# A change to a kernel

A Trainium2 kernel in raw Bass. Each change is traced through the code before it is run; then its result is given, and at the end why.

## The inputs

From the reference program:

~~~python
kernel_name = 'mk_seq_postln_d4_jaxref_r8_9b6edc'
~~~

The reference program's inputs, by name, type and shape:

~~~text
L0_attn_hidden_states: float32 [2, 512, 512]
L0_attn_w_qkv: float32 [768, 512]
L0_attn_b_qkv: float32 [768]
L0_attn_w_dense: float32 [512, 512]
L0_attn_b_dense: float32 [512]
L0_ffn_Wq: float32 [64, 512]
L0_ffn_Wr: float32 [48, 64]
L0_ffn_aux_keys: float32 [128, 64]
L0_ffn_aux_values: float32 [128, 512]
L0_ffn_Wvd: float32 [32, 512]
L0_ffn_Wvu: float32 [512, 32]
L0_ffn_Wu1: float32 [128, 512]
L0_ffn_bu1: float32 [128]
L0_ffn_Wu2: float32 [1, 128]
L0_ffn_bu2: float32 [1]
L0_ffn_gate_w1: float32 []
L0_ffn_gate_bias: float32 []
L0_ffn_log_rel: float32 [128]
L1_attn_Wq: float32 [4096, 512]
L1_attn_Wk: float32 [1024, 512]
L1_attn_Wv: float32 [1024, 512]
L1_attn_Wo: float32 [512, 4096]
L1_ffn_Wg: float32 [1376, 512]
L1_ffn_Wu: float32 [1376, 512]
L1_ffn_Wd: float32 [512, 1376]
L1_ffn_ag: float32 [1376]
L1_ffn_au: float32 [1376]
L1_ffn_ad: float32 [512]
L2_attn_Wq: float32 [512, 512]
L2_attn_bq: float32 [512]
L2_attn_Wk: float32 [512, 512]
L2_attn_bk: float32 [512]
L2_attn_Wv: float32 [512, 512]
L2_attn_bv: float32 [512]
L2_attn_Wo: float32 [512, 512]
L2_attn_bo: float32 [512]
L2_ffn_gate_w: float32 [8, 512]
L2_ffn_base_w: float32 [512, 512]
L2_ffn_base_b: float32 [512]
L2_ffn_lora_A: float32 [8, 16, 512]
L2_ffn_lora_B: float32 [8, 512, 16]
L3_attn_wq: float32 [512, 512]
L3_attn_wk: float32 [512, 128]
L3_attn_wv: float32 [512, 128]
L3_attn_wo: float32 [512, 512]
L3_ffn_w1q: float32 [1376, 128]
L3_ffn_a1: float32 [2, 512]
L3_ffn_b1: float32 [1376, 2]
L3_ffn_w3q: float32 [1376, 128]
L3_ffn_a3: float32 [2, 512]
L3_ffn_b3: float32 [1376, 2]
L3_ffn_w2q: float32 [512, 344]
L3_ffn_a2: float32 [2, 1376]
L3_ffn_b2: float32 [512, 2]
~~~

## The kernel

This version passes the check below. Parts that the changes do not touch are left out, as marked.

~~~python
from contextlib import ExitStack
import numpy as np
import concourse.bass as bass
from concourse import mybir
F32 = mybir.dt.float32
BF16 = mybir.dt.bfloat16
F32R = mybir.dt.float32r
U32 = mybir.dt.uint32
ALU = mybir.AluOpType
ACT = mybir.ActivationFunctionType
AX = mybir.AxisListType
P = 128
NB = 2
T = 512
NT = T // P
D = 512
NC = D // P
EPS = 1e-5
MASKED = -1e30
TAKEN = -3e38
NH, HD = 32, 16
GROUPS = 8
SR = 6 * HD
MR = 3
# ... lines 25 to 32 left out
    def __init__(self, sem, name, per=0):
        self.sem, self.name, self.per, self.total = sem, name, per, 0
    def at(self, n):
        return Signal.batch * self.per + n
# ... lines 37 to 41 left out
    def __init__(self, both):
        self.both = both
# ... lines 44 to 46 left out
    def __init__(self, whole, before):
        self.whole, self.sem, self.before = whole, whole.sem, before
    def at(self, n):
        return self.before + n
class Steps:
    def __init__(self, eng, sig):
        self.eng, self.sig, self.n = eng, sig, 0
    def done(self, ins):
        self.n += 1
        ins.then_inc(self.sig.sem, 1)
        return self.n
    def wait(self, n=None):
        self.eng.wait_ge(self.sig.sem, self.n if n is None else n)
    def link(self, ins):
        self.done(ins)
        self.wait()
def build(nc, d, out):
# ... lines 64 to 68 left out
    def sb(name, shape, dt=F32, where=None):
        return (where or ctx).enter_context(nc.sbuf_tensor(name, shape, dt))
    with ctx:
        PS = ctx.enter_context(nc.psum_tensor("PS", [P, 8, 512], F32))
        XBB = sb("XBB", [P, NB, NT, D])
        XTT = sb("XTT", [P, NB, NC, T])
        XB, XT = PerBatch(XBB), PerBatch(XTT)
        ident_masks = sb("ident_masks", [P, 3, P])
        ident_masks_b = sb("ident_masks_b", [P, 3, P], BF16)
        ident = ident_masks[:, 0]
# ... lines 79 to 81 left out
        ones = sb("ones", [P, P])
        halfneg = sb("halfneg", [P, 1])
        S = sb("S", [P, 2, D])
# ... lines 85 to 88 left out
        LV = sb("LV", [P, NB * NT])
        VST = sb("VST", [P, NB * NT, 6])
        VV = sb("VV", [P, NB * NT, 2])
        iota8 = sb("iota8", [P, 8])
# ... lines 93 to 99 left out
        WC = sb("WC", [P, 4640])
        S_const = sig("const_loaded")
        S_w0, S_w0o, S_w2, S_w3 = sig("w0_loaded"), sig("w0o_loaded"), sig("w2_loaded"), sig("w3_loaded")
        S_f0, S_b2, S_f2, S_f3 = sig("f0_w_loaded"), sig("b2_loaded"), sig("f2_w_loaded"), sig("f3_w_loaded")
# ... lines 104 to 117 left out
            def tensor(self, pe):
                pass
            def scalar(self, act):
                pass
            def vector(self, dve, st):
                pass
            def gpsimd(self, pool):
                pass
        TAIL = "y_ready var_ready rstd_ready x_ready xt_psum_ready xt_ready".split()
# ... lines 127 to 134 stand in the diff
                if not y_tile:
                    n["y_ready"] = 0
                if last:
                    n["xt_psum_ready"] = n["xt_ready"] = 0
                self.s_y, self.s_v, self.s_r, self.s_x, self.s_tp, self.s_t = [
                    s_tail[k].claim(n[k]) for k in TAIL]
            def y_bank(self, t):
                return t if self.banks else t % 2
            def t_bank(self, t):
                return (4 if self.banks else 2) + t % 2
            def turn(self, pe, u, ps):
                pe.wait_ge(self.s_x.sem, self.s_x.at(u + 1))
                for c in range(NC):
                    x = pe.transpose(ps[:, c * P:(c + 1) * P], self.XB[:, u, c * P:(c + 1) * P], ident[:, :])
                x.then_inc(self.s_tp.sem, 1)
            def tensor(self, pe):
                for t in range(NT + 2):
                    if t < NT and self.y:
                        if t >= 2 and not self.banks:
                            pe.wait_ge(self.s_v.sem, self.s_v.at(t - 1))
                        self.y(pe, t, PS[:, self.y_bank(t), :]).then_inc(self.s_y.sem, 1)
                    if t >= 2 and not self.last:
# ... lines 157 to 166 stand in the diff
                    else:
                        dve.wait_ge(self.y_done[0].sem, self.y_done[0].at(self.y_done[1]))
                    if self.biased:
                        dve.wait_ge(self.biased.sem, self.biased.at(NT * self.b + t + 1))
                    if self.mul is not None:
                        st.link(dve.tensor_tensor(src, y, self.mul, ALU.mult))
                        y = src
                    st.link(dve.scalar_tensor_tensor(src, self.XB[:, t, :], self.times, y, ALU.mult, ALU.add))
                    if self.add_t is not None:
                        st.link(dve.tensor_tensor(src, src, self.add_t, ALU.add))
# ... lines 177 to 180 left out
                dve.tensor_scalar(ve[:, t % 2, :], mv[:, t % 2, 1:2], EPS, None, ALU.add)\
                   .then_inc(self.s_v.sem, 1)
            def finish(self, dve, u):
                dve.wait_ge(self.s_r.sem, self.s_r.at(u + 1))
                src = S[:, u % 2, :] if self.y or self.y_done else self.XB[:, u, :]
                dve.tensor_scalar(self.XB[:, u, :], src, mv[:, u % 2, 0:1], rstd[:, u % 2, :],
                                  ALU.subtract, ALU.mult).then_inc(self.s_x.sem, 1)
            def vector(self, dve, st):
                for t in range(NT + 1):
                    if t < NT:
                        self.mean(dve, st, t, PS[:, self.y_bank(t), :] if self.y else
                                  PS[:, 4 + t, :] if self.y_done else None)
                    if t >= 1:
                        self.finish(dve, t - 1)
# ... lines 195 to 202 stand in the diff
                for t in range(NT):
                    self.root(pool, t)
            def take(self, act, t, ps):
                act.wait_ge(self.s_tp.sem, self.s_tp.at(t + 1))
                act.copy(self.XT[:, :, t * P:(t + 1) * P], ps.rearrange("p (c q) -> p c q", c=NC))\
                   .then_inc(self.s_t.sem, 1)
            def scalar(self, act):
                for t in range(0 if self.last else NT):
                    self.take(act, t, PS[:, self.t_bank(t), :])
# ... lines 212 to 235 left out
        s_lv, s_lvd = sig("variance_ready"), sig("logvar_ready")
        def variances(dve, st, b):
            for t in range(NT):
                st.done(dve.bn_stats(VST[:, NT * b + t, :], XBB[:, b, t, :]))
            st.wait()
            for t in range(NT):
                dve.bn_aggr(VV[:, NT * b + t, :], VST[:, NT * b + t, :]).then_inc(s_lv.sem, 1)
        A16 = ExitStack()
        KQ = sb("KQ", [P, 48, T], BF16, A16)
# ... lines 245 to 268 left out
        class Attention16(Stage):
            def __init__(self, W, Wo, nkv, scale, loaded, cols=None, vbias=None, rope=False, bo=None,
# ... lines 271 to 297 left out
                self.tails = [Tail(b, self.y_tile, banks=True, biased=self.on["biased"] if bo is not None else None)
                              for b in range(NB)]
# ... lines 300 to 388 left out
                    pe.wait_ge(on["exp_ready"].sem, on["exp_ready"].at(n - 1))
# ... lines 390 to 447 left out
            def y_tile(self, pe, t, ps):
                return self.out_part(pe, 1, t, NC - 1, t)
# ... lines 450 to 542 left out
                pe.wait_ge(on["exp_ready"].sem, on["exp_ready"].at(10 * last))
# ... lines 544 to 687 left out
            def low(self, pool, m):
                on = self.on
                pool.wait_ge(on["mid_ready"].sem, on["mid_ready"].at(m + 1))
                pool.tensor_tensor(LOW[:, m % 3, :], REST[:, m % 2, :], MID[:, m % 3, :], ALU.subtract)\
                    .then_inc(s16["lo_ready"].sem, 1)
# ... lines 693 to 709 left out
                pool.wait_ge(on["exp_ready"].sem, on["exp_ready"].at(n + 1))
# ... lines 711 to 763 left out
                            .then_inc(s16["biased"].sem, 1)
# ... lines 765 to 799 left out
                   .then_inc(s16["exp_ready"].sem, 1)
# ... lines 801 to 872 left out
            def load_rows(self, sp, m):
# ... lines 874 to 883 left out
                rows = s16["rows%d_loaded" % (m % 3)]
# ... lines 885 to 889 left out
                sp.dma_start(KQ[r * HD:(r + 1) * HD, a:a + 8, :], LOW[:, m % 3, :]).then_inc(rows.sem, 16)
            def high_rows(self, eng, m):
# ... lines 892 to 895 left out
                rows = s16["rows%d_loaded" % (m % 3)]
                eng.wait_ge(on["hi_ready"].sem, on["hi_ready"].at(m + 1))
                for r in (0, 1, 2) if kind == "q" else (2, 3, 4):
                    eng.dma_start(KQ[r * HD:(r + 1) * HD, a:a + 8, :], HI[:, m % 3, :]).then_inc(rows.sem, 16)
            def sync(self, sp, prefetch):
                on = self.on
                n = 24 if self.wide else 16
                ones = KQ[SR:SR + MR, self.slots:self.slots + n, :].bitcast(F32)
                sp.dma_start(ones, d["c_ones"][:, 0:n * T // 2]).then_inc(s16["ones_loaded"].sem, 16)
# ... lines 905 to 912 left out
                for G in range(1, NB * GROUPS):
# ... lines 914 to 917 left out
                        self.load_rows(sp, self.late[G - self.lag])
# ... lines 919 to 936 stand in the diff
            av_psum=1, av_ready=1, p_psum=1, p_ready=1, r_psum=1, learned_psum=1, logvar_psum=1,
            masked_ready=1, exp_ready=1, learned=1, gate_arg=1, gate=1, weights_ready=1,
            wT_psum=1, wT_ready=1).items()}
        c0 = WC[:, :]
        f0_Wq = c0[:, 0:256].rearrange("p (c n) -> p c n", c=NC)
        f0_Wu1 = c0[:, 256:768].rearrange("p (c n) -> p c n", c=NC)
# ... lines 943 to 946 left out
        f0_keysT = c0[0:64, 1520:1648]
        f0_WvuT = c0[0:32, 1648:2160]
# ... lines 949 to 1078 stand in the diff
            "exp recip norm pT_psum pT pv oT_hi oT y added").split()}
        s1_tab = sig("l1_tab_loaded")
        s1_xh, s1_xl = sig("l1_x_hi"), sig("l1_x_lo")
# ... lines 1082 to 1087 left out
        class Attention1(Stage):
            b = 0
            def __init__(self):
                self.tails = [Tail(b) for b in range(NB)]
            def project(self, pe, p):
                u, j = divmod(p, 5)
                g, b = divmod(u, NB)
                if b == 0 and j in (0, 2):
                    k = "a" if j == 0 else "b"
                    pe.wait_ge(s1[k + "_hi"].sem, g + 1)
# ... lines 1098 to 1108 stand in the diff
                                      start=(c == 0 and i == 0), stop=(c == NC - 1 and i == 2))
                    if c == NC - 1:
# ... lines 1111 to 1120 left out
            def scores(self, pe, n, i):
# ... lines 1122 to 1125 left out
                if m >= 2:
                    pe.wait_ge(s1["exp"].sem, m - 1)
# ... lines 1128 to 1236 left out
                dve.wait_ge(s1["exp"].sem, 4 * n + i + 1)
                dve.reciprocal(RCP[:, n % 2, i:i + 1], SM[:, n % 2, i:i + 1]).then_inc(s1["recip"].sem, 1)
            def vector(self, dve, st):
# ... lines 1240 to 1266 left out
                last = self.tails[0]
# ... lines 1268 to 1288 left out
            def high(self, act, g, which):
                if which == "a":
# ... lines 1291 to 1293 left out
                    act.copy(A1H[:, :, :], A1[:, :, 0:256]).then_inc(s1["a_hi"].sem, 1)
                elif which == "b":
# ... lines 1296 to 1298 left out
                    act.copy(B1H[:, :, :], B1).then_inc(s1["b_hi"].sem, 1)
                else:
                    act.wait_ge(s1["wo_loaded"].sem, 16 * (g + 1))
                    if g:
                        act.wait_ge(s1["y"].sem, 4 * NB * g)
                    act.copy(Wo1H[:, :, :], Wo1).then_inc(s1["wo_hi"].sem, 1)
# ... lines 1305 to 1322 stand in the diff
                if (b, h) == (0, 2):
                    return g, "wo"
# ... lines 1325 to 1328 left out
            def scalar(self, act):
                self.x_high(act, 1)
                for n in range(GQ * NU):
                    if self.parts(n):
                        self.high(act, *self.parts(n))
                    for i in range(NT):
# ... lines 1335 to 1340 left out
                        act.activation(PR[:, n % 2, at:at + w], PS[:, 2 + i % 2, 0:w],
                                       ACT.Exp, bias=NX[:, n % 2, i:i + 1],
                                       accum_out=SM[:, n % 2, i:i + 1]).then_inc(s1["exp"].sem, 1)
# ... lines 1344 to 1363 left out
            def low(self, pool, g, which):
# ... lines 1365 to 1422 left out
        RING = 4
# ... lines 1424 to 1431 left out
        WH = sb("WH", [P, RING, 1536], F32R, F1)
        WL = sb("WL", [P, RING, 1536], F32R, F1)
# ... lines 1434 to 1443 left out
        class Ffn1(Stage):
            def __init__(self, b):
                self.b, self.tail = b, Tail(b, y_done=(f1["down"], M1), mul=AD[:, :])
            def tensor(self, pe):
                for m in range(M1 + 1):
# ... lines 1449 to 1466 left out
                    if m >= 1:
                        k = m - 1
                        high, low = WH[:, k % RING, 1024:1536], WL[:, k % RING, 1024:1536]
                        pe.wait_ge(f1["h_lo"].sem, f1["h_lo"].at(k + 1))
                        for t in range(NT):
                            rows = slice(t * P, (t + 1) * P)
# ... lines 1473 to 1477 left out
            def high(self, act, m):
                act.wait_ge(f1[f"w{m % RING}"].sem, f1[f"w{m % RING}"].at(16 * (m // RING + 1)))
                if m >= RING:
                    act.wait_ge(f1["down"].sem, f1["down"].at(m - RING + 1))
                act.copy(WH[:, m % RING, :], f1w[m % RING]).then_inc(f1["w_hi"].sem, 1)
# ... lines 1483 to 1499 left out
            def vector(self, dve, st):
# ... lines 1501 to 1507 left out
                for m in range(M1):
# ... lines 1509 to 1512 left out
                    dve.tensor_tensor(HL[:, m % 2, :], H1[:, m % 2, :], HH[:, m % 2, :].bitcast(F32),
                                      ALU.subtract).then_inc(f1["h_lo"].sem, 1)
                self.tail.vector(dve, st)
            def gpsimd(self, pool):
                for m in range(M1):
                    pool.wait_ge(f1["w_hi"].sem, f1["w_hi"].at(m + 1))
                    w = f1w[m % RING]
                    pool.tensor_tensor(WL[:, m % RING, :], w, WH[:, m % RING, :].bitcast(F32), ALU.subtract)\
                        .then_inc(f1["w_lo"].sem, 1)
                self.tail.gpsimd(pool)
            def load(self, sp, m):
                sp.dma_start(f1w[m % RING], d["f1_w"][m]).then_inc(f1[f"w{m % RING}"].sem, 16)
            def sync(self, sp):
# ... lines 1526 to 1536 left out
                for m in range(RING, M1):
                    sp.wait_ge(f1["w_lo"].sem, f1["w_lo"].at(m - RING + 1))
                    self.load(sp, m)
                    if m in (4, 5, 6, 7) and self.b == 0:
# ... lines 1541 to 1554 stand in the diff
        f2_base = WC[:, 0:2048].rearrange("p (c n) -> p c n", c=NC)
        f2_ga = WC[:, 2048:2592].rearrange("p (c n) -> p c n", c=NC)
# ... lines 1557 to 1623 stand in the diff
        Z = sb("Z", [LR, T], F32R, F3)
# ... lines 1625 to 1640 left out
        class Ffn3(Stage):
            def __init__(self, b):
                self.b, self.tail = b, Tail(b, self.y_tile, last=True)
            def y_tile(self, pe, t, ps):
                for k in range(3):
                    pe.matmul(ps, HS[:, k, t * P:(t + 1) * P], f3_w2[:, k, :], start=(k == 0), stop=False)
                return pe.matmul(ps, Z2[:, t * P:(t + 1) * P], B2[:, :], start=False, stop=True)
# ... lines 1648 to 1686 left out
            def vector(self, dve, st):
                if self.b == 0:
                    low = slice(64, 96)
# ... lines 1690 to 1698 left out
                low = slice(32, 64)
# ... lines 1700 to 1712 left out
            def gpsimd(self, pool):
                if self.b == 0:
                    low, up = slice(64, 96), slice(M3 * P, 2 * M3 * P)
                    pool.wait_ge(f3_b_hi.sem, 2)
                    pool.tensor_tensor(BP[low, up], f3_b[low, up], BP[low, up].bitcast(F32), ALU.subtract)\
                        .then_inc(f3_b_lo.sem, 1)
                self.tail.gpsimd(pool)
# ... lines 1720 to 1730 left out
        def load0(eng):
            eng.wait_ge(S_w0.sem, 16)
            eng.wait_ge(S_xT[0].sem, 16)
        def bias0(eng):
            eng.wait_ge(S_w0o.sem, 16 * 3)
        def load2(eng):
            eng.wait_ge(S_w2.sem, 16 * 4)
        def bias2(eng):
            eng.wait_ge(S_b2.sem, 16 * 2)
        def load3(eng):
            eng.wait_ge(S_w3.sem, 16 * 3)
        def prefetch0(sp, k):
            if k == 0:
                sp.dma_start(WC[:, 0:2293], d["f0_w"]).then_inc(S_f0.sem, 16)
                sp.wait_ge(a0.on["rest_ready"].sem, a0.on["rest_ready"].at(NB * 5))
                a1.first(sp)
        def prefetch2(sp, k):
# ... lines 1748 to 1751 left out
            else:
                at = slice((0, 2048, 4096)[k - 1], (2048, 4096, 5120)[k - 1])
                sp.dma_start(WA[:, at], d["w3"][:, at]).then_inc(S_w3.sem, 16)
        def prefetch3(sp, k):
            at = slice(1248 * k, 1248 * (k + 1))
            sp.dma_start(WB[:, at], d["f3_w"][:, at]).then_inc(S_f3.sem, 16)
# ... lines 1758 to 1768 stand in the diff
        block = ctx.enter_context(nc.Block())
# ... lines 1770 to 1787 left out
        def _(dve):
            dve.memset(ones[:, :], 1.0).then_inc(start.sem, 1)
# ... lines 1790 to 1808 left out
        def _(sp):
            def until(stage):
                sp.wait_ge(S_bar.sem, 4 * (stages.index(stage) + 1))
            sp.dma_start(XTT[:, 0], d["xT"][0]).then_inc(S_xT[0].sem, 16)
# ... lines 1813 to 1818 left out
            sp.dma_start(XTT[:, 1], d["xT"][1]).then_inc(S_xT[1].sem, 16)
# ... lines 1820 to 1831 left out
            until(a1)
# ... lines 1833 to 1835 left out
            f1s[1].sync(sp)
# ... lines 1837 to 1843 stand in the diff
            sp.dma_start(A2[:, :, :], d["f3_a2"]).then_inc(f3_a2_loaded.sem, 16)
            for b in range(NB):
                until(f3s[b])
# ... lines 1847 to 1853 left out
def tables():
# ... lines 1855 to 1865 left out
    rows = lambda a, b: np.repeat(np.concatenate([a, b], 1).T, 8, axis=0)
# ... lines 1867 to 1882 left out
def layout(i):
# ... lines 1884 to 1910 left out
    bc = lambda v: np.tile(v.reshape(1, -1), (P, 1))
# ... lines 1912 to 1980 left out
~~~

## The check

Each version is built for the chip and then run in the instruction-level simulator with its race detector on. The run must end, and the outputs must be finite and agree with the reference within bounds. A version can fail by a data race, a semaphore race, a deadlock, NaN or inf, wrong values, a read of memory that it has not written, or a refusal by the build. The simulator fills memory that was never written with NaN and refuses most reads of bytes that still belong to an earlier tile.

## Change 1, to the kernel above

~~~diff
--- before.py
+++ after.py
@@ -127,8 +127,9 @@
         s_tail = {k: sig("tail_" + k) for k in TAIL}
         class Tail(Stage):
             def __init__(self, b, y_tile=None, y_done=None, mul=None, add=None, times=1.0,
-                         last=False, banks=False, biased=None):
+                         last=False, banks=False, biased=None, after=None):
                 self.times, self.banks, self.b, self.biased = times, banks, b, biased
+                self.before = after
                 self.XB, self.XT = XBB[:, b], XTT[:, b]
                 self.y, self.y_done, self.mul, self.add_t, self.last = y_tile, y_done, mul, add, last
                 n = dict.fromkeys(TAIL, NT)
@@ -157,10 +158,14 @@
                         if t >= 4:
                             pe.wait_ge(self.s_t.sem, self.s_t.at(t - 3))
                         self.turn(pe, t - 2, PS[:, self.t_bank(t), :])
+            def slot_free(self, eng, t):
+                if t >= 2:
+                    eng.wait_ge(self.s_x.sem, self.s_x.at(t - 1))
+                elif self.before:
+                    eng.wait_ge(self.before.s_x.sem, self.before.s_x.at(NT - 1 + t))
             def mean(self, dve, st, t, y):
                 src = S[:, t % 2, :]
-                if t >= 2:
-                    dve.wait_ge(self.s_x.sem, self.s_x.at(t - 1))
+                self.slot_free(dve, t)
                 if y is not None:
                     if self.y:
                         dve.wait_ge(self.s_y.sem, self.s_y.at(t + 1))
@@ -195,8 +200,7 @@
                 dve.wait_ge(self.s_x.sem, self.s_x.at(NT))
             def root(self, pool, t):
                 pool.wait_ge(self.s_v.sem, self.s_v.at(t + 1))
-                if t >= 2:
-                    pool.wait_ge(self.s_x.sem, self.s_x.at(t - 1))
+                self.slot_free(pool, t)
                 pool.tensor_tensor(rstd[:, t % 2, :], ve[:, t % 2, :], halfneg[:, :], ALU.pow)\
                     .then_inc(self.s_r.sem, 1)
             def gpsimd(self, pool):
@@ -919,18 +923,18 @@
                     if G >= 12:
                         prefetch(sp, G - 12)
         F0 = ExitStack()
-        QF = sb("QF", [64, T], F32, F0)
-        GEL = sb("GEL", [P, T], F32, F0)
+        QF = sb("QF", [64, NB, T], F32, F0)
+        GEL = sb("GEL", [P, NB, T], F32, F0)
         RKT = sb("RKT", [48, P], F32, F0)
         G = sb("G", [64, 2 * P], F32, F0)
         AVT = sb("AVT", [32, P], F32, F0)
         PT0 = sb("PT0", [P, D], F32, F0)
-        RS = sb("RS", [P, NT, 2 * P], F32, F0)
-        MRP = sb("MRP", [P, NT, P], F32, F0)
+        RS = sb("RS", [P, NB, NT, 2 * P], F32, F0)
+        MRP = sb("MRP", [P, NB, NT, P], F32, F0)
         M8 = sb("M8", [P, NT, 8], F32, F0)
-        EX = sb("EX", [P, NT, P], F32, F0)
-        W0T = sb("W0T", [P, T], F32, F0)
-        GA = sb("GA", [P, 12, NT], F32, F0)
+        EX = sb("EX", [P, NB, NT, P], F32, F0)
+        W0T = sb("W0T", [P, NB, T], F32, F0)
+        GA = sb("GA", [P, 12, NB * NT], F32, F0)
         F0.close()
         f0 = {k: sig("f0_" + k, n) for k, n in dict(
             q_psum=1, q_ready=1, u_psum=1, gelu_ready=1, rk_psum=1, rk_ready=1, g_psum=1, g_ready=1,
@@ -949,130 +953,180 @@
         f0_lr = c0[:, 2160:2288]
         f0_bu1, f0_Wu2, f0_bu2, f0_gw, f0_gb = [c0[:, 2288 + i:2289 + i] for i in range(5)]
         class Ffn0(Stage):
-            def __init__(self, b):
-                self.b, self.tail = b, Tail(b, self.y_tile, times=2.0)
-            def y_tile(self, pe, t, ps):
-                return pe.matmul(ps, W0T[:, t * P:(t + 1) * P], PT0[:, :], start=True, stop=True)
+            b = 0
+            def __init__(self):
+                one = Tail(0, self.y_tile, times=2.0)
+                self.tails = [one, Tail(1, self.y_tile, times=2.0, after=one)]
+            def y_tile(self, pe, b, t):
+                return pe.matmul(self.y_bank(b, t), W0T[:, b, t * P:(t + 1) * P], PT0[:, :], start=True, stop=True)
+            def y_bank(self, b, t):
+                return PS[:, (4, 0)[b] + t % 2, :]
+            def x_bank(self, b, t):
+                return PS[:, (6, 2)[b] + t % 2, :]
+            def routes(self, b):
+                return PS[:, 4:6, :] if b == 0 else PS[:, 0:2, :]
             def tensor(self, pe):
                 pe.wait_ge(S_f0.sem, 16)
                 def mms(ps, pairs, s):
                     for i, (a, b) in enumerate(pairs):
                         x = pe.matmul(ps, a, b, start=(i == 0), stop=(i == len(pairs) - 1))
                     x.then_inc(f0[s].sem, 1)
-                mms(PS[0:64, 0, :], [(f0_Wq[:, c, :], XT[:, c, :]) for c in range(NC)], "q_psum")
-                mms(PS[:, 1, :], [(f0_Wu1[:, c, :], XT[:, c, :]) for c in range(NC)], "u_psum")
                 mms(PS[0:48, 2, 0:P], [(f0_WrT, f0_keysT)], "rk_psum")
                 mms(PS[0:32, 3, 0:P], [(f0_Wvd[:, c, :], f0_avT[:, c, :]) for c in range(NC)], "av_psum")
-                pe.wait_ge(f0["rk_ready"].sem, f0["rk_ready"].at(1))
+                mms(PS[0:64, 0, :], [(f0_Wq[:, c, :], XTT[:, 0, c, :]) for c in range(NC)], "q_psum")
+                pe.wait_ge(f0["rk_ready"].sem, 1)
                 mms(PS[0:64, 2, 0:P], [(f0_Wr, RKT[:, :])], "g_psum")
-                pe.wait_ge(f0["av_ready"].sem, f0["av_ready"].at(1))
+                pe.wait_ge(f0["av_ready"].sem, 1)
                 mms(PS[:, 3, :], [(AVT[:, :], f0_WvuT)], "p_psum")
-                pe.wait_ge(f0["g_ready"].sem, f0["g_ready"].at(1))
-                pe.wait_ge(f0["q_ready"].sem, f0["q_ready"].at(1))
+                for b in range(NB):
+                    if b:
+                        mms(PS[0:64, 6, :], [(f0_Wq[:, c, :], XTT[:, 1, c, :]) for c in range(NC)], "q_psum")
+                    mms(PS[:, 7 if b else 1, :], [(f0_Wu1[:, c, :], XTT[:, b, c, :]) for c in range(NC)], "u_psum")
+                    pe.wait_ge(f0["g_ready"].sem, 1)
+                    pe.wait_ge(f0["q_ready"].sem, b + 1)
+                    if b:
+                        pe.wait_ge(f0["gelu_ready"].sem, 1)
+                    for t in range(NT):
+                        x = pe.matmul(self.routes(b)[:, t // 2, 256 * (t % 2):256 * (t % 2) + 256],
+                                      QF[:, b, t * P:(t + 1) * P], G[:, :], start=True, stop=True)
+                    x.then_inc(f0["r_psum"].sem, 1)
+                for b in range(NB):
+                    pe.wait_ge(f0["gelu_ready"].sem, b + 1)
+                    for t in range(NT):
+                        x = pe.matmul(PS[:, 6, 4 * b + t:4 * b + t + 1], GEL[:, b, t * P:(t + 1) * P], f0_Wu2,
+                                      start=True, stop=True)
+                x.then_inc(f0["learned_psum"].sem, 1)
+                pe.wait_ge(s_lvd.sem, 1)
+                mms(PS[:, 2, 256:256 + NB * NT], [(ones[:, :], LV[:, :])], "logvar_psum")
+                self.turn_weights(pe, 0)
+                pe.wait_ge(f0["wT_ready"].sem, 1)
+                for n in range(NB * NT + 2):
+                    if n < NB * NT:
+                        b, t = divmod(n, NT)
+                        if n == NT:
+                            pe.wait_ge(f0["wT_ready"].sem, 2)
+                        if t >= 2:
+                            pe.wait_ge(self.tails[b].s_v.sem, self.tails[b].s_v.at(t - 1))
+                        self.y_tile(pe, b, t).then_inc(self.tails[b].s_y.sem, 1)
+                    if n == 1:
+                        self.turn_weights(pe, 1)
+                    if n >= 2:
+                        b, t = divmod(n - 2, NT)
+                        if t >= 2:
+                            pe.wait_ge(self.tails[b].s_t.sem, self.tails[b].s_t.at(t - 1))
+                        self.tails[b].turn(pe, t, self.x_bank(b, t))
+            def turn_weights(self, pe, b):
+                pe.wait_ge(f0["weights_ready"].sem, b + 1)
+                if b:
+                    pe.wait_ge(f0["wT_ready"].sem, 1)
+                else:
+                    pe.wait_ge(f0["p_ready"].sem, 1)
                 for t in range(NT):
-                    x = pe.matmul(PS[:, 4 + t // 2, 256 * (t % 2):256 * (t % 2) + 256],
-                                  QF[:, t * P:(t + 1) * P], G[:, :], start=True, stop=True)
-                x.then_inc(f0["r_psum"].sem, 1)
-                pe.wait_ge(f0["gelu_ready"].sem, f0["gelu_ready"].at(1))
+                    x = pe.transpose(PS[:, 3, t * P:(t + 1) * P], EX[:, b, t, :], ident[:, :])
+                x.then_inc(f0["wT_psum"].sem, 1)
+            def scalar(self, act):
+                act.wait_ge(s_lv.sem, NB * NT)
+                act.activation(LV[:, :], VV[:, :, 1], ACT.Ln, bias=1.0).then_inc(s_lvd.sem, 1)
+                for b in range(NB):
+                    act.wait_ge(f0["u_psum"].sem, b + 1)
+                    act.activation(GEL[:, b, :], PS[:, 7 if b else 1, :], ACT.Gelu_apprx_tanh, bias=f0_bu1)\
+                       .then_inc(f0["gelu_ready"].sem, 1)
+                for b in range(NB):
+                    act.wait_ge(f0["masked_ready"].sem, b + 1)
+                    act.activation(EX[:, b], MRP[:, b], ACT.Exp).then_inc(f0["exp_ready"].sem, 1)
+                    if b == 0:
+                        a1.high(act, 0, "a")
+                        a1.high(act, 0, "b")
+                act.wait_ge(f0["learned_psum"].sem, 1)
+                act.activation(GA[:, 3, :], PS[:, 6, 0:NB * NT], ACT.Sigmoid, bias=f0_bu2)\
+                   .then_inc(f0["learned"].sem, 1)
+                act.wait_ge(f0["gate_arg"].sem, 1)
+                act.activation(GA[:, 7, :], GA[:, 5, :], ACT.Sigmoid).then_inc(f0["gate"].sem, 1)
+                for b in range(NB):
+                    act.wait_ge(f0["wT_psum"].sem, b + 1)
+                    act.copy(W0T[:, b, :], PS[:, 3, :]).then_inc(f0["wT_ready"].sem, 1)
+                for b in range(NB):
+                    for t in range(NT):
+                        self.tails[b].take(act, t, self.x_bank(b, t))
+                    if b == 0:
+                        a1.x_high(act, 0)
+            def gpsimd(self, pool):
+                a1.low(pool, 0, "a")
+                self.tails[0].gpsimd(pool)
                 for t in range(NT):
-                    x = pe.matmul(PS[:, 6, t:t + 1], GEL[:, t * P:(t + 1) * P], f0_Wu2,
-                                  start=True, stop=True)
-                x.then_inc(f0["learned_psum"].sem, 1)
-                if self.b == 0:
-                    pe.wait_ge(s_lvd.sem, 1)
-                    mms(PS[:, 7, 0:NB * NT], [(ones[:, :], LV[:, :])], "logvar_psum")
-                pe.wait_ge(f0["weights_ready"].sem, f0["weights_ready"].at(1))
-                for t in range(NT):
-                    x = pe.transpose(PS[:, 4, t * P:(t + 1) * P], EX[:, t, :], ident[:, :])
-                x.then_inc(f0["wT_psum"].sem, 1)
-                pe.wait_ge(f0["wT_ready"].sem, f0["wT_ready"].at(1))
-                pe.wait_ge(f0["p_ready"].sem, f0["p_ready"].at(1))
-                self.tail.tensor(pe)
-            def scalar(self, act):
-                act.wait_ge(f0["u_psum"].sem, f0["u_psum"].at(1))
-                act.activation(GEL[:, :], PS[:, 1, :], ACT.Gelu_apprx_tanh, bias=f0_bu1)\
-                   .then_inc(f0["gelu_ready"].sem, 1)
-                if self.b == 0:
-                    act.wait_ge(s_lv.sem, NB * NT)
-                    act.activation(LV[:, :], VV[:, :, 1], ACT.Ln, bias=1.0).then_inc(s_lvd.sem, 1)
-                else:
-                    a1.early_scalar(act)
-                act.wait_ge(f0["masked_ready"].sem, f0["masked_ready"].at(1))
-                act.activation(EX[:, :, :], MRP[:, :, :], ACT.Exp).then_inc(f0["exp_ready"].sem, 1)
-                act.wait_ge(f0["learned_psum"].sem, f0["learned_psum"].at(1))
-                act.activation(GA[:, 3, :], PS[:, 6, 0:NT], ACT.Sigmoid, bias=f0_bu2)\
-                   .then_inc(f0["learned"].sem, 1)
-                act.wait_ge(f0["gate_arg"].sem, f0["gate_arg"].at(1))
-                act.activation(GA[:, 7, :], GA[:, 5, :], ACT.Sigmoid).then_inc(f0["gate"].sem, 1)
-                act.wait_ge(f0["wT_psum"].sem, f0["wT_psum"].at(1))
-                act.copy(W0T[:, :], PS[:, 4, :]).then_inc(f0["wT_ready"].sem, 1)
-                self.tail.scalar(act)
-            def gpsimd(self, pool):
-                if self.b == NB - 1:
-                    a1.early_gpsimd(pool)
-                self.tail.gpsimd(pool)
-            def vector(self, dve, st):
-                dve.wait_ge(S_f0.sem, 16)
-                dve.wait_ge(f0["rk_psum"].sem, f0["rk_psum"].at(1))
-                dve.tensor_copy(RKT[:, :], PS[0:48, 2, 0:P]).then_inc(f0["rk_ready"].sem, 1)
-                dve.wait_ge(f0["av_psum"].sem, f0["av_psum"].at(1))
-                dve.tensor_copy(AVT[:, :], PS[0:32, 3, 0:P]).then_inc(f0["av_ready"].sem, 1)
-                dve.wait_ge(f0["q_psum"].sem, f0["q_psum"].at(1))
-                dve.tensor_copy(QF[:, :], PS[0:64, 0, :]).then_inc(f0["q_ready"].sem, 1)
-                dve.wait_ge(f0["g_psum"].sem, f0["g_psum"].at(1))
-                st.done(dve.tensor_scalar(G[:, 0:P], PS[0:64, 2, 0:P], 1.0 / np.sqrt(48.0), None, ALU.mult))
-                dve.tensor_scalar(G[:, P:2 * P], f0_keysT, 0.125, None, ALU.mult)\
-                   .then_inc(f0["g_ready"].sem, 1)
-                dve.wait_ge(f0["p_psum"].sem, f0["p_psum"].at(1))
-                dve.tensor_copy(PT0[:, :], PS[:, 3, :]).then_inc(f0["p_ready"].sem, 1)
-                if self.b == 0:
-                    variances(dve, st, NB - 1)
-                dve.wait_ge(f0["r_psum"].sem, f0["r_psum"].at(1))
-                rps = PS[:, 4:6, :].rearrange("p a (s h n) -> p (a s) h n", s=2, h=2)
-                rs = RS[:, :, :].rearrange("p t (h n) -> p t h n", h=2)
+                    self.tails[1].root(pool, t)
+                    if t == 2:
+                        a1.x_low(pool, 0, (0,))
+                a1.x_low(pool, 0, (1, 2, 3))
+            def choose(self, dve, st, b):
+                dve.wait_ge(f0["r_psum"].sem, b + 1)
+                rps = self.routes(b).rearrange("p a (s h n) -> p (a s) h n", s=2, h=2)
+                rs = RS[:, b].rearrange("p t (h n) -> p t h n", h=2)
                 for h in range(2):
                     st.done(dve.tensor_tensor(rs[:, :, h, :], rps[:, :, h, :],
                                               f0_lr.unsqueeze(1).to_broadcast([P, NT, P]), ALU.add))
                 st.wait()
                 for t in range(NT):
-                    st.done(dve.max(M8[:, t, :], RS[:, t, 0:P]))
+                    st.done(dve.max(M8[:, t, :], RS[:, b, t, 0:P]))
                 st.wait()
                 for t in range(NT):
-                    st.done(dve.match_replace(MRP[:, t, :], M8[:, t, :], RS[:, t, 0:P], TAKEN))
+                    st.done(dve.match_replace(MRP[:, b, t, :], M8[:, t, :], RS[:, b, t, 0:P], TAKEN))
                 st.wait()
-                st.link(dve.tensor_scalar(MRP[:, :, :], MRP[:, :, :], TAKEN, 1.0, ALU.is_equal, ALU.subtract))
-                st.link(dve.scalar_tensor_tensor(MRP[:, :, :], MRP[:, :, :], -MASKED, RS[:, :, P:2 * P],
-                                                 ALU.mult, ALU.add))
-                st.link(dve.tensor_reduce(GA[:, 10, :], MRP[:, :, :], AX.X, ALU.max))
-                dve.tensor_tensor(MRP[:, :, :], MRP[:, :, :],
-                                  GA[:, 10, :].unsqueeze(2).to_broadcast([P, NT, P]), ALU.subtract)\
+                mrp, top = MRP[:, b], GA[:, 10, b * NT:(b + 1) * NT]
+                st.link(dve.tensor_scalar(mrp, mrp, TAKEN, 1.0, ALU.is_equal, ALU.subtract))
+                st.link(dve.scalar_tensor_tensor(mrp, mrp, -MASKED, RS[:, b, :, P:2 * P], ALU.mult, ALU.add))
+                st.link(dve.tensor_reduce(top, mrp, AX.X, ALU.max))
+                dve.tensor_tensor(mrp, mrp, top.unsqueeze(2).to_broadcast([P, NT, P]), ALU.subtract)\
                    .then_inc(f0["masked_ready"].sem, 1)
-                if self.b == 0:
-                    dve.wait_ge(f0["logvar_psum"].sem, f0["logvar_psum"].at(1))
-                    st.link(dve.tensor_reduce(GA[:, 8, 0:1], PS[:, 7, 0:NB * NT], AX.X, ALU.add))
-                    st.link(dve.tensor_scalar(GA[:, 8, 1:2], GA[:, 8, 0:1], 1.0 / (NB * T), 1e-6,
-                                              ALU.mult, ALU.add))
-                    st.link(dve.reciprocal(GA[:, 8, 2:3], GA[:, 8, 1:2]))
-                st.link(dve.tensor_scalar(GA[:, 9, :], LV[:, self.b * NT:(self.b + 1) * NT], GA[:, 8, 2:3], 0.5,
-                                          ALU.mult, ALU.mult))
-                dve.wait_ge(f0["learned"].sem, f0["learned"].at(1))
+            def vector(self, dve, st):
+                variances(dve, st, NB - 1)
+                dve.wait_ge(S_f0.sem, 16)
+                dve.wait_ge(f0["rk_psum"].sem, 1)
+                dve.tensor_copy(RKT[:, :], PS[0:48, 2, 0:P]).then_inc(f0["rk_ready"].sem, 1)
+                dve.wait_ge(f0["av_psum"].sem, 1)
+                dve.tensor_copy(AVT[:, :], PS[0:32, 3, 0:P]).then_inc(f0["av_ready"].sem, 1)
+                dve.wait_ge(f0["q_psum"].sem, 1)
+                dve.tensor_copy(QF[:, 0, :], PS[0:64, 0, :]).then_inc(f0["q_ready"].sem, 1)
+                dve.wait_ge(f0["g_psum"].sem, 1)
+                st.done(dve.tensor_scalar(G[:, 0:P], PS[0:64, 2, 0:P], 1.0 / np.sqrt(48.0), None, ALU.mult))
+                dve.tensor_scalar(G[:, P:2 * P], f0_keysT, 0.125, None, ALU.mult)\
+                   .then_inc(f0["g_ready"].sem, 1)
+                dve.wait_ge(f0["p_psum"].sem, 1)
+                dve.tensor_copy(PT0[:, :], PS[:, 3, :]).then_inc(f0["p_ready"].sem, 1)
+                self.choose(dve, st, 0)
+                dve.wait_ge(f0["q_psum"].sem, 2)
+                dve.tensor_copy(QF[:, 1, :], PS[0:64, 6, :]).then_inc(f0["q_ready"].sem, 1)
+                self.choose(dve, st, 1)
+                dve.wait_ge(f0["logvar_psum"].sem, 1)
+                st.link(dve.tensor_reduce(GA[:, 8, 0:1], PS[:, 2, 256:256 + NB * NT], AX.X, ALU.add))
+                st.link(dve.tensor_scalar(GA[:, 8, 1:2], GA[:, 8, 0:1], 1.0 / (NB * T), 1e-6, ALU.mult, ALU.add))
+                st.link(dve.reciprocal(GA[:, 8, 2:3], GA[:, 8, 1:2]))
+                st.link(dve.tensor_scalar(GA[:, 9, :], LV[:, :], GA[:, 8, 2:3], 0.5, ALU.mult, ALU.mult))
+                dve.wait_ge(f0["learned"].sem, 1)
                 st.link(dve.scalar_tensor_tensor(GA[:, 4, :], GA[:, 3, :], 2.5, GA[:, 9, :], ALU.mult, ALU.add))
                 st.link(dve.tensor_scalar(GA[:, 4, :], GA[:, 4, :], 0.0, 5.0, ALU.max, ALU.min))
                 st.link(dve.tensor_scalar(GA[:, 4, :], GA[:, 4, :], 0.5, 1.0 / 1.5, ALU.subtract, ALU.mult))
                 st.link(dve.tensor_scalar(GA[:, 4, :], GA[:, 4, :], 0.0, 1.0, ALU.max, ALU.min))
                 dve.tensor_scalar(GA[:, 5, :], GA[:, 4, :], f0_gw, f0_gb, ALU.mult, ALU.add)\
                    .then_inc(f0["gate_arg"].sem, 1)
-                dve.wait_ge(f0["gate"].sem, f0["gate"].at(1))
+                dve.wait_ge(f0["exp_ready"].sem, NB)
+                st.done(dve.tensor_reduce(GA[:, 2, :], EX[:, :, :, :].rearrange("p b t n -> p (b t) n"), AX.X, ALU.add))
+                dve.wait_ge(f0["gate"].sem, 1)
                 st.link(dve.tensor_scalar(GA[:, 11, :], GA[:, 7, :], 0.05, None, ALU.is_ge))
-                st.link(dve.tensor_tensor(GA[:, 7, :], GA[:, 7, :], GA[:, 11, :], ALU.mult))
-                dve.wait_ge(f0["exp_ready"].sem, f0["exp_ready"].at(1))
-                st.link(dve.tensor_reduce(GA[:, 2, :], EX[:, :, :], AX.X, ALU.add))
+                st.done(dve.tensor_tensor(GA[:, 7, :], GA[:, 7, :], GA[:, 11, :], ALU.mult))
                 st.link(dve.reciprocal(GA[:, 2, :], GA[:, 2, :]))
                 st.link(dve.tensor_tensor(GA[:, 2, :], GA[:, 2, :], GA[:, 7, :], ALU.mult))
-                dve.tensor_tensor(EX[:, :, :], EX[:, :, :],
-                                  GA[:, 2, :].unsqueeze(2).to_broadcast([P, NT, P]), ALU.mult)\
-                   .then_inc(f0["weights_ready"].sem, 1)
-                self.tail.vector(dve, st)
+                for b in range(NB):
+                    w = GA[:, 2, b * NT:(b + 1) * NT]
+                    dve.tensor_tensor(EX[:, b], EX[:, b], w.unsqueeze(2).to_broadcast([P, NT, P]), ALU.mult)\
+                       .then_inc(f0["weights_ready"].sem, 1)
+                for n in range(NB * NT + 1):
+                    if n < NB * NT:
+                        b, t = divmod(n, NT)
+                        self.tails[b].mean(dve, st, t, self.y_bank(b, t))
+                    if n:
+                        self.tails[(n - 1) // NT].finish(dve, (n - 1) % NT)
+                dve.wait_ge(self.tails[1].s_x.sem, self.tails[1].s_x.at(NT))
         NG, NU = 8, 16
         s1 = {k: sig("l1_" + k) for k in (
             "a_loaded b_loaded wo_loaded a_hi a_lo b_hi b_lo wo_hi wo_lo proj read rope v_psum v_ready scores negmax "
@@ -1098,11 +1152,12 @@
                     pe.wait_ge(s1[k + "_lo"].sem, g + 1)
                 if g == 0 and j == 0:
                     pe.wait_ge(s1_xh.sem, NC * (b + 1))
-                    pe.wait_ge(s1_xl.sem, NC * (b + 1))
                 if p >= 2:
                     pe.wait_ge(s1["read"].sem, p - 1)
                 w, n = (A1H, A1L) if j < 2 else (B1H, B1L), (P, 0, 0, P, 2 * P)[j]
                 for c in range(NC):
+                    if g == 0 and j == 0:
+                        pe.wait_ge(s1_xl.sem, NC * b + c + 1)
                     pairs = ((w[0], XH[b]), (w[1], XH[b]), (w[0], XL[b]))
                     for i, (a, x) in enumerate(pairs):
                         x = pe.matmul(PS[:, p % 2, :], a[:, c, n:n + P], x[:, c, :],
@@ -1305,18 +1360,11 @@
             def x_high(self, act, b):
                 for c in range(NC):
                     act.copy(XH[b][:, c, :], XTT[:, b, c, :]).then_inc(s1_xh.sem, 1)
-            def x_low(self, pool, b):
-                for c in range(NC):
+            def x_low(self, pool, b, parts=range(NC)):
+                for c in parts:
                     pool.wait_ge(s1_xh.sem, NC * b + c + 1)
                     pool.tensor_tensor(XL[b][:, c, :], XTT[:, b, c, :], XH[b][:, c, :].bitcast(F32), ALU.subtract)\
                         .then_inc(s1_xl.sem, 1)
-            def early_scalar(self, act):
-                self.x_high(act, 0)
-                self.high(act, 0, "a")
-                self.high(act, 0, "b")
-            def early_gpsimd(self, pool):
-                self.x_low(pool, 0)
-                self.low(pool, 0, "a")
             def parts(self, n):
                 u, h = divmod(n, GQ)
                 g, b = divmod(u, NB)
@@ -1541,14 +1589,14 @@
                         at = slice((m - 4) * 2048, (m - 3) * 2048)
                         sp.dma_start(WA[:, at], d["w2"][:, at]).then_inc(S_w2.sem, 16)
         F2 = ExitStack()
-        LO = sb("LO", [P, NT, P], F32, F2)
-        LG = sb("LG", [P, NT, 8], F32, F2)
-        M82 = sb("M82", [P, NT, 8], F32, F2)
-        I8 = sb("I8", [P, NT, 8], U32, F2)
-        IF = sb("IF", [P, NT, 2], F32, F2)
-        WF = sb("WF", [P, 2, NT, 8], F32, F2)
-        GW = sb("GW", [P, 4, NT], F32, F2)
-        LT = sb("LT", [P, T], F32, F2)
+        LO = sb("LO", [P, NB, NT, P], F32, F2)
+        LG = sb("LG", [P, NB * NT, 8], F32, F2)
+        M82 = sb("M82", [P, NB * NT, 8], F32, F2)
+        I8 = sb("I8", [P, NB * NT, 8], U32, F2)
+        IF = sb("IF", [P, NB * NT, 2], F32, F2)
+        WF = sb("WF", [P, 2, NB * NT, 8], F32, F2)
+        GW = sb("GW", [P, 4, NB * NT], F32, F2)
+        LT = sb("LT", [P, NB, T], F32, F2)
         F2.close()
         f2 = {k: sig("f2_" + k, n) for k, n in dict(
             low_psum=1, diff=1, exp=1, low_ready=1, lT_psum=1, lT_ready=1).items()}
@@ -1557,67 +1605,100 @@
         f2_B = WC[:, 2592:3104]
         f2_b = WC[:, 3104:3616]
         class Ffn2(Stage):
-            def __init__(self, b):
-                self.b, self.tail = b, Tail(b, self.y_tile, add=f2_b)
-            def y_tile(self, pe, t, ps):
+            b = 0
+            def __init__(self):
+                one = Tail(0, self.low_part, add=f2_b)
+                self.tails = [one, Tail(1, self.low_part, add=f2_b, after=one)]
+            def base_part(self, pe, b, t):
                 for c in range(NC):
-                    pe.matmul(ps, XT[:, c, t * P:(t + 1) * P], f2_base[:, c, :], start=(c == 0), stop=False)
-                return pe.matmul(ps, LT[:, t * P:(t + 1) * P], f2_B, start=False, stop=True)
-            def low(self, t):
-                return PS[:, 4 + t // 2, 256 * (t % 2):256 * (t % 2) + 136]
+                    pe.matmul(PS[:, t, :], XTT[:, b, c, t * P:(t + 1) * P], f2_base[:, c, :], start=(c == 0), stop=False)
+            def low_part(self, pe, b, t):
+                return pe.matmul(PS[:, t, :], LT[:, b, t * P:(t + 1) * P], f2_B, start=False, stop=True)
+            def low(self):
+                return PS[:, 4:8, :].rearrange("p a (s n) -> p (a s) n", s=2)
+            def x_bank(self, t):
+                return PS[:, 5 + 2 * (t % 2), :]
             def tensor(self, pe):
                 pe.wait_ge(S_f2.sem, 16)
+                for b in range(NB):
+                    for t in range(NT):
+                        for c in range(NC):
+                            x = pe.matmul(self.low()[:, NT * b + t, 0:136], XTT[:, b, c, t * P:(t + 1) * P],
+                                          f2_ga[:, c, :], start=(c == 0), stop=(c == NC - 1))
+                x.then_inc(f2["low_psum"].sem, 1)
                 for t in range(NT):
-                    for c in range(NC):
-                        x = pe.matmul(self.low(t), XT[:, c, t * P:(t + 1) * P], f2_ga[:, c, :],
-                                      start=(c == 0), stop=(c == NC - 1))
-                x.then_inc(f2["low_psum"].sem, 1)
-                pe.wait_ge(f2["low_ready"].sem, f2["low_ready"].at(1))
+                    self.base_part(pe, 0, t)
+                for b in range(NB):
+                    pe.wait_ge(f2["low_ready"].sem, b + 1)
+                    for t in range(NT):
+                        x = pe.transpose(PS[:, 4 + 2 * b, t * P:(t + 1) * P], LO[:, b, t, :], ident[:, :])
+                    x.then_inc(f2["lT_psum"].sem, 1)
+                one, two = self.tails
+                pe.wait_ge(f2["lT_ready"].sem, 1)
                 for t in range(NT):
-                    x = pe.transpose(PS[:, 6, t * P:(t + 1) * P], LO[:, t, :], ident[:, :])
-                x.then_inc(f2["lT_psum"].sem, 1)
-                pe.wait_ge(f2["lT_ready"].sem, f2["lT_ready"].at(1))
-                self.tail.tensor(pe)
+                    self.low_part(pe, 0, t).then_inc(one.s_y.sem, 1)
+                pe.wait_ge(f2["lT_ready"].sem, 2)
+                for t in range(NT):
+                    pe.wait_ge(one.s_v.sem, one.s_v.at(t + 1))
+                    self.base_part(pe, 1, t)
+                    self.low_part(pe, 1, t).then_inc(two.s_y.sem, 1)
+                    if t >= 2:
+                        pe.wait_ge(one.s_t.sem, one.s_t.at(t - 1))
+                    one.turn(pe, t, self.x_bank(t))
+                for t in range(NT):
+                    pe.wait_ge(*((two.s_t.sem, two.s_t.at(t - 1)) if t >= 2 else (one.s_t.sem, one.s_t.at(t + 3))))
+                    two.turn(pe, t, self.x_bank(t))
             def scalar(self, act):
-                act.wait_ge(f2["diff"].sem, f2["diff"].at(1))
+                act.wait_ge(f2["diff"].sem, 1)
                 act.activation(GW[:, 1, :], GW[:, 0, :], ACT.Exp).then_inc(f2["exp"].sem, 1)
-                act.wait_ge(f2["lT_psum"].sem, f2["lT_psum"].at(1))
-                act.copy(LT[:, :], PS[:, 6, :]).then_inc(f2["lT_ready"].sem, 1)
-                self.tail.scalar(act)
+                for b in range(NB):
+                    act.wait_ge(f2["lT_psum"].sem, b + 1)
+                    act.copy(LT[:, b, :], PS[:, 4 + 2 * b, :]).then_inc(f2["lT_ready"].sem, 1)
+                for tail in self.tails:
+                    for t in range(NT):
+                        tail.take(act, t, self.x_bank(t))
             def gpsimd(self, pool):
-                self.tail.gpsimd(pool)
+                for tail in self.tails:
+                    tail.gpsimd(pool)
             def vector(self, dve, st):
+                N = NB * NT
                 dve.wait_ge(S_f2.sem, 16)
-                dve.wait_ge(f2["low_psum"].sem, f2["low_psum"].at(1))
-                for t in range(NT):
-                    st.done(dve.tensor_copy(LG[:, t, :], self.low(t)[:, P:P + 8]))
+                dve.wait_ge(f2["low_psum"].sem, 1)
+                st.link(dve.tensor_copy(LG[:, :, :], self.low()[:, :, P:P + 8]))
+                for n in range(N):
+                    st.done(dve.max(M82[:, n, :], LG[:, n, :]))
                 st.wait()
-                for t in range(NT):
-                    st.done(dve.max(M82[:, t, :], LG[:, t, :]))
-                st.wait()
-                for t in range(NT):
-                    st.done(dve.max_index(I8[:, t, :], M82[:, t, :], LG[:, t, :]))
                 dve.tensor_tensor(GW[:, 0, :], M82[:, :, 1], M82[:, :, 0], ALU.subtract)\
                    .then_inc(f2["diff"].sem, 1)
+                for n in range(N):
+                    st.done(dve.max_index(I8[:, n, :], M82[:, n, :], LG[:, n, :]))
                 st.wait()
-                st.done(dve.tensor_copy(IF[:, :, :], I8[:, :, 0:2]))
-                dve.wait_ge(f2["exp"].sem, f2["exp"].at(1))
+                st.link(dve.tensor_copy(IF[:, :, :], I8[:, :, 0:2]))
+                bc = lambda a: a.unsqueeze(2).to_broadcast([P, N, 8])
+                for k in range(2):
+                    st.done(dve.tensor_tensor(WF[:, k, :, :], iota8[:, :].unsqueeze(1).to_broadcast([P, N, 8]),
+                                              bc(IF[:, :, k]), ALU.is_equal))
+                dve.wait_ge(f2["exp"].sem, 1)
                 st.link(dve.tensor_scalar(GW[:, 2, :], GW[:, 1, :], 1.0, None, ALU.add))
                 st.link(dve.reciprocal(GW[:, 2, :], GW[:, 2, :]))
                 st.link(dve.tensor_scalar(GW[:, 2, :], GW[:, 2, :], 2.0, None, ALU.mult))
                 st.link(dve.tensor_tensor(GW[:, 3, :], GW[:, 2, :], GW[:, 1, :], ALU.mult))
-                bc = lambda a: a.unsqueeze(2).to_broadcast([P, NT, 8])
                 for k in range(2):
-                    st.link(dve.tensor_tensor(WF[:, k, :, :], iota8[:, :].unsqueeze(1).to_broadcast([P, NT, 8]),
-                                              bc(IF[:, :, k]), ALU.is_equal))
-                    st.link(dve.tensor_tensor(WF[:, k, :, :], WF[:, k, :, :], bc(GW[:, 2 + k, :]), ALU.mult))
+                    st.done(dve.tensor_tensor(WF[:, k, :, :], WF[:, k, :, :], bc(GW[:, 2 + k, :]), ALU.mult))
+                st.wait()
                 st.link(dve.tensor_tensor(WF[:, 0, :, :], WF[:, 0, :, :], WF[:, 1, :, :], ALU.add))
-                for t in range(NT):
-                    x = dve.tensor_tensor(LO[:, t, :].rearrange("p (e r) -> p e r", e=8),
-                                          self.low(t)[:, 0:P].rearrange("p (e r) -> p e r", e=8),
-                                          WF[:, 0, t, :].unsqueeze(2).to_broadcast([P, 8, 16]), ALU.mult)
-                x.then_inc(f2["low_ready"].sem, 1)
-                self.tail.vector(dve, st)
+                for b in range(NB):
+                    rows = slice(b * NT, (b + 1) * NT)
+                    dve.tensor_tensor(LO[:, b].rearrange("p t (e r) -> p t e r", e=8),
+                                      self.low()[:, rows, 0:P].rearrange("p t (e r) -> p t e r", e=8),
+                                      WF[:, 0, rows, :].unsqueeze(3).to_broadcast([P, NT, 8, 16]), ALU.mult)\
+                       .then_inc(f2["low_ready"].sem, 1)
+                for n in range(N + 1):
+                    if n < N:
+                        self.tails[n // NT].mean(dve, st, n % NT, PS[:, n % NT, :])
+                    if n:
+                        self.tails[(n - 1) // NT].finish(dve, (n - 1) % NT)
+                dve.wait_ge(self.tails[1].s_x.sem, self.tails[1].s_x.at(NT))
         F3 = ExitStack()
         XS = sb("XS", [P, T], F32, F3)
         LR = 96
@@ -1758,11 +1839,11 @@
             if k == 3:
                 sp.dma_start(f3_b, d["f3_b"]).then_inc(S_f3.sem, 16)
         a0 = Attention16(W0, Wo0, 8, 1.0 / 16, load0, bcols[:, 0:5], b0v, True, bo0, bias_loaded=bias0)
-        f0s = [Ffn0(b) for b in range(NB)]
+        f0s = [Ffn0()]
         a1 = Attention1()
         f1s = [Ffn1(b) for b in range(NB)]
         a2 = Attention16(W2, Wo2, 32, 0.25, load2, bcols[:, 5:13], b2v, False, bo2, bias_loaded=bias2)
-        f2s = [Ffn2(b) for b in range(NB)]
+        f2s = [Ffn2()]
         a3 = Attention16(W3, Wo3, 8, 0.25, load3)
         f3s = [Ffn3(b) for b in range(NB)]
         stages = [a0, *f0s, a1, *f1s, a2, *f2s, a3, *f3s]
@@ -1837,7 +1918,7 @@
             Signal.batch = 0
             until(f1s[1])
             a2.sync(sp, prefetch2)
-            until(f2s[1])
+            until(f2s[-1])
             a3.sync(sp, prefetch3)
             until(a3)
             sp.dma_start(B2[:, :], d["f3_b2"]).then_inc(f3_a2_loaded.sem, 16)
~~~

### Trace

1. Hunks in order.
 - Tail: new `after`, stored as `self.before`; `slot_free` replaces two waits on `s_x`.
 - F0 buffers QF, GEL, RS, MRP, EX, W0T and GA gain a batch dimension.
 - Ffn0 becomes one stage for both batches, with new PSUM banks, PE order, ACT order and Pool order. `a1.high`, `a1.low`, `x_high` and `x_low` are called inside it.
 - `project` waits on `s1_xl` per `c`.
 - `x_low` takes `parts`; `early_scalar` and `early_gpsimd` go.
 - F2 buffers double, and Ffn2 is merged with banks 0-3 for y, 4-7 for low, 4 and 6 for lT, 5 and 7 for x.
 - The stage lists hold one Ffn0 and one Ffn2; `until(f2s[-1])`.

2. Does `slot_free` protect S, mv, ve and rstd across the two tails? Tail 1 with t=0 waits `before.s_x.at(3)`, meaning finish of tail 0's u=0..2; slot 0 was last used by u=2. With t=1 it waits `at(4)`, u=3, slot 1. On DVE, trip n=3 runs mean(0,3) and finish(0,2). Trip n=4 runs mean(1,0), whose wait is already met, then finish(0,3). Trip n=5 runs mean(1,1), needing 4. Pool `root` waits likewise. The tails share semaphores through `claim`, with `at` returning `before + n`; every engine serves tail 0 before tail 1 for each signal, so the counts stay in order.

3. Ffn0 PSUM, first half. rk takes bank 2, av bank 3, q0 bank 0. g reuses bank 2 after `rk_ready` 1, and p reuses bank 3 after `av_ready` 1. u0 is bank 1, routes(0) banks 4-5. For b=1, q is bank 6, u bank 7, and routes(1) is banks 0-1 after `q_ready` 2 and `gelu_ready` 1. Bank 0 was read by the first QF copy and bank 1 by the first Gelu, so both are covered. The learned matmuls use bank 6, columns 0-7; the second `q_ready` was waited first. Logvar in bank 2 follows `g_ready`.

4. Ffn0 PSUM, tail. `turn_weights(0)` writes bank 3 after `p_ready`; `turn_weights(1)` rewrites it after `wT_ready` 1, when ACT has read it. y(0,0) and y(0,1) use banks 4 and 5, read in `choose(0)`, whose reads end before `weights_ready`. At n=2, y(0,2) waits `s_v.at(1)`, and turn(0,0) uses bank 6, whose learned read precedes the gate. At n=3 bank 7 is free after `gelu_ready` 2. At n=4, y(1,0) waits `wT_ready` 2 and writes bank 0. At n=6 turn(1,0) uses bank 2, whose logvar read precedes `gate_arg`. At n=7 bank 3 is free by `wT_ready` 2. The last trip n=9 turns (1,3) after `s_t.at(2)`. No bank is left open.

5. Ffn0 DVE. `choose(1)` reuses M8 after the `st.wait()` that closed `match_replace`. The `st.done` on `GA[:, 2, :]` is covered by the following `st.link`, which waits the total; the reciprocal's link likewise covers the preceding `GA[:, 7, :]` product. The EX scaling for both batches reads a linked GA.

6. Ffn0 ACT. The moved call is:
 `for t in range(NT): self.tails[b].take(act, t, self.x_bank(b, t))`
 `if b == 0: a1.x_high(act, 0)`.
 `take` is `act.copy(self.XT[:, :, t * P:(t + 1) * P], ...).then_inc(self.s_t.sem, 1)`, with XT = XTT[:, 0]. `x_high` is `act.copy(XH[b][:, c, :], XTT[:, b, c, :]).then_inc(s1_xh.sem, 1)`, printed whole, with no wait. What orders the first XH copy, which reads XTT[:, 0, 0, 0:512], behind take t=3, which writes columns 384-511 of every c?

7. Between them ACT executes nothing else. Take 3 waits `s_tp.at(4)` and increments `s_t`; the only waits on tail 0's `s_t` are on PE, for `at(1)` at n=4 and `at(2)` at n=5. None reaches ACT before `x_high`. Even take 2 has no completion seen by ACT.

8. Does the ACT queue itself order write before read? The Trainium skill's PSUM page calls ScalarE strict FIFO, which is issue order. Its VectorE page says a same-engine read-after-write without a semaphore is not safe, with measured stale tails on DVE and a stale ScalarE accumulator output used as the next op's scale. The kernel observes that rule on DVE: `st.link` follows each dependent write. For ACT-to-ACT data through SBUF, the skill gives only that accumulator case, and it points the same way.

9. What the old code did: `early_scalar` called `x_high(act, 0)` within Ffn0 batch 1, a stage after batch 0's takes, and `x_high(act, 1)` opens a1. A stage boundary, counted on `S_bar`, stood between the takes and the copies. Merging the stages removed that boundary for batch 0 and put no wait on `s_t` in its place. This is an unordered write and read of XTT on one engine, on every schedule.

10. Pool. `a1.low(pool, 0, "a")` needs `a_hi`, given by ACT after the first Exp, so nothing circular. `x_low(0, (0,))` after root(1,2) needs `s1_xh` 1, which ACT gives before tail 1's takes and after tail 0's; tail 0 needs nothing from tail 1's fourth root. No deadlock. In a1, PE waits `s1_xl` up to c+1 before each c, which covers XL.

11. F0 space: about 18.4 KiB grows to about 32.5 KiB per partition. Where XH, XL, A1 and B1 lie relative to F0 is in omitted lines; no conclusion drawn.

12. Ffn2. Low tiles n=0..7 sit in banks 4 to 7. lT b=0 overwrites bank 4 after `low_ready` 1, when DVE has finished banks 4-5; DVE's b=1 read touches only 6-7. `base_part(1, t)` rewrites bank t after `one.s_v.at(t + 1)`. The turns use 5 and 7; two.turn t=0 waits `one.s_t.at(3)`, t=1 `at(4)`. At n=4 DVE mean(1,0) needs y of tail 1, issued by PE at t=0, so no cycle. The opened accumulation in bank t is not cleared by matmuls into other banks. The LO operands are four-dimensional and dim 0 is the partition.

13. Weighing: the merged bank schedule and tail counts hold. The one certain fault is `x_high` reading XTT[:, 0] behind the just-issued takes on ACT without a wait. The race detector should report it in Ffn0, before values could be compared. The residual doubt is whether it treats ScalarE's own order as sufficient. The forecast is a data race.

Verdict before the run: it fails with a data race (chance of passing: 17 in 100).

### Result

The version failed with a data race.

~~~text
RaceCondition: Single-core race (core 0)
READ(XTT) without proper synchronization with prior op WRITE(XTT) which is Activation instruction #248, but this READ is only synchronized with Activation instructions through #247.
Prior Instruction I-12061 : ACT TensorCopy wait:S[tail_xt_psum_ready]>=11 out=[dt.float32@XTT_set+256:[[4096, 128], [512, 4], [1, 128]]] in=[dt.float32@PS_set+3072:[[4096, 128], [1, 512]]]  update:S[tail_xt_ready]++1
Current Instruction I-12064 : ACT TensorCopy out=[dt.float32r@XHa_set:[[2048, 128], [1, 512]]] in=[dt.float32@XTT_set:[[4096, 128], [1, 512]]]  update:S[l1_x_hi]++1
~~~

## Trying a fix

Steps 6, 7 and 9 found this fault. Activation #248, waiting for `tail_xt_psum_ready` 11 and writing `XTT+256`, is tail 0's take t=2; the `XHa` copy opens the moved `x_high`. A repair must make ACT wait for all four takes there.

~~~diff
--- before.py
+++ after.py
@@ -1050,4 +1050,5 @@
                         self.tails[b].take(act, t, self.x_bank(b, t))
                     if b == 0:
+                        act.wait_ge(self.tails[0].s_t.sem, self.tails[0].s_t.at(NT))
                         a1.x_high(act, 0)
             def gpsimd(self, pool):
~~~

The wait counts tail 0's four increments of `s_t`, all issued earlier on ACT, so it covers takes 2 and 3 and cannot block itself. Tail 1's increments come after it in the same queue, so the count is exact. Pool's `x_low` follows through `s1_xh`. The remaining risk is a second fault that this one hid: the larger F0 buffers against `XH` or `XL`, placed in omitted lines, or the merged Ffn2, which the message does not test. Chance of passing: 83 in 100.

The patched version passed the check.

The pass confirms that the wait orders takes 2 and 3 before `x_high`; the patched version was not run on a chip. The patch cures the fault and adds no more order than the read needs: c=0 already reads all 512 columns. It gives up any overlap of the first `XH` copy with the last takes. The merge stays, and the printed code shows no other place to mend.

## Why change 1 failed

The rule comes from the message: a later read on the same engine needs an ordering that covers the writer's completion. The Trainium skill's VectorE page agrees on same-engine read-after-write. Before the change, no printed wait protected `x_high(act, 0)`; the stage boundary likely did, in left-out lines. Harm on a chip is unclear: the measured ScalarE case is an accumulator output, not copy after copy.

The trace in hindsight. Steps 6 to 9 decided it and reached the real cause.

Step 7 is false in "None reaches ACT before `x_high`": `at(1)` and `at(2)` reach ACT through `s_tp`, whose wait in take 3 covers takes 0 and 1. Its remark that take 2 is unseen holds.

Step 2's "whose wait is already met" is false: finish(0,2) has only been issued, and the wait holds until it completes.

Step 8's "`st.link` follows each dependent write" is too wide: `choose` puts `st.done` on each `dve.max` and one `st.wait()` before `match_replace`. The reads are still ordered.

Step 11's "about 18.4 KiB" is 18752 bytes, 18.3 KiB; 32.5 stands.

Step 9 rested on left-out barrier lines. The result settles step 13's doubt: ScalarE's own order does not satisfy the detector. The patched version's pass shows no further fault in the merged schedule in the simulator.

To carry over. When two stages are merged, list each read that relied on the boundary between them. For a read behind a write on the same engine, trace which completions the last wait really covers, through other engines too.
